# Full adaLN block (linear attention plus sorted top-1 experts) written as a hand-synchronised five-engine kernel

A Trainium2 kernel in raw Bass, reviewed for correctness before it was run.

## The reference

~~~python
import numpy as np
import jax
import jax.numpy as jnp
def _softmax(x, axis=-1):
    return jax.nn.softmax(x, axis=axis)
def _gelu(x):
    return jax.nn.gelu(x, approximate=True)
def _silu(x):
    return jax.nn.silu(x)
def _sigmoid(x):
    return jax.nn.sigmoid(x)
def _layernorm(x, axis=-1, eps=1e-05):
    m = jnp.mean(x, axis=axis, keepdims=True)
    v = jnp.var(x, axis=axis, keepdims=True)
    return (x - m) / jnp.sqrt(v + eps)
def _scatter_add(tgt, idx, src, axis=0):
    return tgt.at[idx].add(src)
def _segment_sum(src, seg, n):
    return jax.ops.segment_sum(src, seg, n)
kernel_name = 'mk_adaln_d1_jaxref_r8_b84751'
def setup_inputs(seed: int=0):
    np.random.seed(seed)
    _w = jnp.asarray
    def _L0_attn_setup():
        import jax, jax.numpy as jnp
        import numpy as np
        import math
        D_MODEL = 128
        NHEAD = 16
        M = 32
        D_K = D_MODEL // NHEAD
        EPS = 1e-06
        def create_orf(key, d_k, m):
            k1, k2 = jax.random.split(key)
            n_blocks = math.ceil(m / d_k)
            blocks = jax.random.normal(k1, (n_blocks, d_k, d_k), dtype=jnp.float32)
            q, _ = jnp.linalg.qr(blocks)
            scale = jnp.linalg.norm(jax.random.normal(k2, (m, d_k), dtype=jnp.float32), axis=1)
            return scale[:, None] * q.reshape(-1, d_k)[:m]
        def feature_map(x, orf):
            m, d_k = orf.shape
            proj = x @ orf.T / d_k ** 0.25
            norm = jnp.sum(x * x, axis=-1, keepdims=True) / (2.0 * math.sqrt(d_k))
            return (jnp.exp(proj - norm) + EPS) / math.sqrt(m)
        key = jax.random.key(seed)
        ks = jax.random.split(key, 10)
        s = 1.0 / math.sqrt(D_MODEL)
        inp = {'x': jax.random.normal(ks[0], (4, 512, D_MODEL), dtype=jnp.float32)}
        names = ['q', 'k', 'v', 'o']
        for i, n in enumerate(names):
            inp[f'W{n}'] = jax.random.uniform(ks[1 + 2 * i], (D_MODEL, D_MODEL), dtype=jnp.float32, minval=-s, maxval=s)
            inp[f'b{n}'] = jax.random.uniform(ks[2 + 2 * i], (D_MODEL,), dtype=jnp.float32, minval=-s, maxval=s)
        inp['orf'] = create_orf(ks[9], D_K, M)
        return inp
    _L0_attn_in = _L0_attn_setup()
    def _L0_ffn_setup():
        import jax, jax.numpy as jnp
        import numpy as np
        B, T, D, DFF, E = (4, 256, 128, 512, 8)
        key = jax.random.key(seed)
        ks = jax.random.split(key, 4)
        s_in = 1.0 / np.sqrt(D)
        s_ff = 1.0 / np.sqrt(DFF)
        return {'x': jax.random.normal(ks[0], (B, T, D), dtype=jnp.float32), 'gate_W': jax.random.normal(ks[1], (D, E), dtype=jnp.float32) * s_in, 'gate_b': jnp.zeros((E,), dtype=jnp.float32), 'W1': jax.random.normal(ks[2], (E, D, DFF), dtype=jnp.float32) * s_in, 'b1': jnp.zeros((E, DFF), dtype=jnp.float32), 'W2': jax.random.normal(ks[3], (E, DFF, D), dtype=jnp.float32) * s_ff, 'b2': jnp.zeros((E, D), dtype=jnp.float32)}
    _L0_ffn_in = _L0_ffn_setup()
    _L0_c = _w((lambda *s: np.random.randn(*s).astype(np.float32) * 0.05)(16, 128))
    _L0_wmod = _w((lambda *s: np.random.randn(*s).astype(np.float32) * 0.05)(128, 6 * 128) * 128 ** (-0.5))
    _d = {'L0_attn_x': _L0_attn_in['x'], 'L0_attn_Wq': _L0_attn_in['Wq'], 'L0_attn_bq': _L0_attn_in['bq'], 'L0_attn_Wk': _L0_attn_in['Wk'], 'L0_attn_bk': _L0_attn_in['bk'], 'L0_attn_Wv': _L0_attn_in['Wv'], 'L0_attn_bv': _L0_attn_in['bv'], 'L0_attn_Wo': _L0_attn_in['Wo'], 'L0_attn_bo': _L0_attn_in['bo'], 'L0_attn_orf': _L0_attn_in['orf'], 'L0_ffn_gate_W': _L0_ffn_in['gate_W'], 'L0_ffn_gate_b': _L0_ffn_in['gate_b'], 'L0_ffn_W1': _L0_ffn_in['W1'], 'L0_ffn_b1': _L0_ffn_in['b1'], 'L0_ffn_W2': _L0_ffn_in['W2'], 'L0_ffn_b2': _L0_ffn_in['b2'], 'L0_c': _L0_c, 'L0_wmod': _L0_wmod}
    _x0 = _d['L0_attn_x']
    _d['L0_attn_x'] = jax.random.normal(jax.random.fold_in(jax.random.key(seed), 1), (16, 512, 128), dtype=_x0.dtype)
    del _x0
    return _d
def reference(L0_attn_x, L0_attn_Wq, L0_attn_bq, L0_attn_Wk, L0_attn_bk, L0_attn_Wv, L0_attn_bv, L0_attn_Wo, L0_attn_bo, L0_attn_orf, L0_ffn_gate_W, L0_ffn_gate_b, L0_ffn_W1, L0_ffn_b1, L0_ffn_W2, L0_ffn_b2, L0_c, L0_wmod):
    def _L0_attn_ref(x, Wq, bq, Wk, bk, Wv, bv, Wo, bo, orf):
        import jax, jax.numpy as jnp
        import numpy as np
        import math
        D_MODEL = 128
        NHEAD = 16
        M = 32
        D_K = D_MODEL // NHEAD
        EPS = 1e-06
        def create_orf(key, d_k, m):
            k1, k2 = jax.random.split(key)
            n_blocks = math.ceil(m / d_k)
            blocks = jax.random.normal(k1, (n_blocks, d_k, d_k), dtype=jnp.float32)
            q, _ = jnp.linalg.qr(blocks)
            scale = jnp.linalg.norm(jax.random.normal(k2, (m, d_k), dtype=jnp.float32), axis=1)
            return scale[:, None] * q.reshape(-1, d_k)[:m]
        def feature_map(x, orf):
            m, d_k = orf.shape
            proj = x @ orf.T / d_k ** 0.25
            norm = jnp.sum(x * x, axis=-1, keepdims=True) / (2.0 * math.sqrt(d_k))
            return (jnp.exp(proj - norm) + EPS) / math.sqrt(m)
        B, L, D = x.shape
        H, dh = (NHEAD, D // NHEAD)
        def split(y):
            return y.reshape(B, L, H, dh).transpose(0, 2, 1, 3).reshape(B * H, L, dh)
        q = feature_map(split(x @ Wq.T + bq), orf)
        k = feature_map(split(x @ Wk.T + bk), orf)
        v = split(x @ Wv.T + bv)
        kv = jnp.einsum('nlm,nld->nmd', k, v)
        ksum = jnp.sum(k, axis=1)
        buf = jnp.concatenate([kv, ksum[..., None]], axis=-1)
        out = jnp.einsum('nlm,nmd->nld', q, buf)
        out = out[..., :-1] / out[..., -1:]
        out = out.reshape(B, H, L, dh).transpose(0, 2, 1, 3).reshape(B, L, D)
        return out @ Wo.T + bo
    def _L0_ffn_ref(x, gate_W, gate_b, W1, b1, W2, b2):
        import jax, jax.numpy as jnp
        import numpy as np
        B, T, D, DFF, E = (4, 256, 128, 512, 8)
        b, t, d = x.shape
        num_experts = gate_W.shape[-1]
        logits = jnp.einsum('btd,de->bte', x, gate_W) + gate_b
        top1 = jnp.argmax(logits, axis=-1).reshape(-1)
        flat_x = x.reshape(b * t, d)
        out = jnp.zeros_like(flat_x)
        for e in range(num_experts):
            mask = (top1 == e).astype(x.dtype)[:, None]
            h = jax.nn.gelu(flat_x * mask @ W1[e] + b1[e], approximate=False)
            out = out + (h @ W2[e] + b2[e]) * mask
        return out.reshape(b, t, d)
    x = L0_attn_x
    mod = (_silu(L0_c) @ L0_wmod).reshape(L0_c.shape[0], 6, 1, -1)
    sa, ca, ga, sb, cb, gb = (mod[:, 0], mod[:, 1], mod[:, 2], mod[:, 3], mod[:, 4], mod[:, 5])
    ga = (2 * (ga >= 0) - 1) * jnp.maximum(jnp.abs(ga), 0.25)
    gb = (2 * (gb >= 0) - 1) * jnp.maximum(jnp.abs(gb), 0.25)
    h = _layernorm(x, axis=-1) * (1 + ca) + sa
    x = x + ga * _L0_attn_ref(h, L0_attn_Wq, L0_attn_bq, L0_attn_Wk, L0_attn_bk, L0_attn_Wv, L0_attn_bv, L0_attn_Wo, L0_attn_bo, L0_attn_orf)
    h = _layernorm(x, axis=-1) * (1 + cb) + sb
    x = x + gb * _L0_ffn_ref(h, L0_ffn_gate_W, L0_ffn_gate_b, L0_ffn_W1, L0_ffn_b1, L0_ffn_W2, L0_ffn_b2)
    return x
_drawn_inputs = setup_inputs
def setup_inputs(seed=0):
    import zlib
    import numpy as np
    out = dict(_drawn_inputs(seed))
    spreads = {'L0_ffn_gate_b': (0.0, 0.1), 'L0_ffn_b1': (0.0, 0.1), 'L0_ffn_b2': (0.0, 0.1)}
    factors = {}
    for name, (base, spread) in spreads.items():
        noise = np.random.default_rng([zlib.crc32(name.encode()), seed]).standard_normal(out[name].shape)
        drawn = base * np.exp(spread * noise) if base else spread * noise
        out[name] = jnp.asarray(drawn.astype(out[name].dtype))
    for name, factor in factors.items():
        out[name] = (out[name] * factor).astype(out[name].dtype)
    return out
~~~

## The kernel

A first version; none has passed the check yet.

The kernel computes the whole block on one core: modulation, layer norm, random-feature attention, a second layer norm and a top-1 mixture of experts. Attention is software-pipelined over 16 batches, with all of x resident in SBUF and one semaphore per producer. Tokens are then counted, scattered by expert into 128-row blocks, run through 72 expert blocks in a four-deep pipeline, gathered back and added to the residual. SBUF is kept in budget by giving dead tensors a second use (`hT`, `den`, `rden`, `qf`, `stack`, part of `h2all`).

~~~python
from contextlib import ExitStack
import numpy as np
import concourse.bass as bass
from concourse import mybir
F32 = mybir.dt.float32
BF16 = mybir.dt.bfloat16
I32 = mybir.dt.int32
ACT = mybir.ActivationFunctionType
ALU = mybir.AluOpType
AX = mybir.AxisListType
B, L, D = 16, 512, 128
NH, DH, M = 16, 8, 32
E, DFF = 8, 512
P = 128
LT = L // P
NT = B * LT
NC = NH * M // P
CW = NC and D // NC
FC = DFF // P
NBLK = NT + E
U = 4
FEPS = 1e-6
LNEPS = 1e-5
GMIN = 0.25
KP = P + 2
ROWS = 4
GA, SB, CB, GB = range(ROWS)
W_QA, W_QB, W_KA, W_KB, W_V, W_O = (i * P for i in range(6))
W_ORF = 6 * P
W_GATE = W_ORF + 2 * P
W_BIAS = W_GATE + CW
W_B1 = W_BIAS + 4
W_CT = W_B1 + E * FC
W_END = W_CT + B
C_ID, C_MASK, C_TRI, C_NORM = 0, P, 2 * P, 3 * P
C_SCAN = C_NORM + 2 * P
C_PREF = C_SCAN + NT * E
C_BLK = C_PREF + E
C_END = C_BLK + NBLK
R_BV, R_BO, R_GB, R_B2 = 0, D, 2 * D, 2 * D + E
R_END = R_B2 + E * D
class Steps:
    def __init__(self, eng, sem, base):
        self.eng, self.sem, self.base, self.n = eng, sem, base, 0
    def mark(self, instruction):
        instruction.then_inc(self.sem, 1)
        self.n += 1
    def wait(self):
        self.eng.wait_ge(self.sem, self.base + self.n)
def build(nc, x, weights, consts, rows, wmod, w1, w2, out):
    xs = nc.dram_tensor("sorted_tokens", [NBLK * P, D], F32).ap()
    ys = nc.dram_tensor("sorted_results", [NBLK * P, D], F32).ap()
    mods = nc.dram_tensor("modulation_rows", [B, ROWS * D], F32).ap()
    with ExitStack() as ctx:
        def sb(name, shape, dt=F32):
            return ctx.enter_context(nc.sbuf_tensor(name, shape, dt))
        def pb(name):
            return ctx.enter_context(nc.psum_tensor(name, [P, 512], F32))
        def sem(name):
            return ctx.enter_context(nc.semaphore(name))
        xall = sb("xall", [P, NT, D])
        h2all = sb("h2all", [P, NT, D])
        modb = sb("modb", [P, B, ROWS, D])
        wsb = sb("wsb", [P, W_END])
        csb = sb("csb", [P, C_END])
        rsb = sb("rsb", [P, R_END])
        w1sb = sb("w1sb", [P, E * DFF])
        w2sb = sb("w2sb", [P, E * DFF])
        feat_w = sb("feat_w", [P, 2 * P])
        ones32 = sb("ones32", [P, CW])
        mhalf = sb("mhalf", [P, LT])
        zeros = sb("zeros", [P, 9 * D])
        wmod_sb = h2all[:, 0:6, :].rearrange("p a b -> p (a b)")
        silu = sb("silu", [P, 3, B])
        modrow = sb("modrow", [B, ROWS, D])
        gsign = sb("gsign", [B, 2, D])
        ca1 = sb("ca1", [P, B])
        sa = sb("sa", [P, B])
        st1 = sb("st1", [P, LT, 6])
        mv1 = sb("mv1", [P, LT, 3])
        ve1 = sb("ve1", [P, LT])
        rstd1 = sb("rstd1", [P, LT])
        st2 = sb("st2", [P, LT, 6])
        mv2 = sb("mv2", [P, LT, 3])
        ve2 = sb("ve2", [P, LT])
        rstd2 = sb("rstd2", [P, LT])
        xn1 = sb("xn1", [P, LT, D])
        xn2 = sb("xn2", [P, LT, D])
        hT = sb("hT", [P, L])
        stack = [sb(f"stack{i}", [P, L]) for i in range(4)]
        v_sb = sb("v_sb", [P, LT, D])
        kf = sb("kf", [P, LT, NC, KP])
        qf = sb("qf", [P, NC, L])
        kvT = sb("kvT", [P, 2 * P])
        kvsum = sb("kvsum", [P, 2])
        kveps = sb("kveps", [P, 2])
        kvm = sb("kvm", [P, 2 * P])
        den = sb("den", [P, L])
        rden = sb("rden", [P, L])
        oT = sb("oT", [P, L])
        wo = sb("wo", [P, D])
        bog = sb("bog", [P, D])
        h2 = sb("h2", [P, LT, D])
        h2T = sb("h2T", [P, L])
        lgT = sb("lgT", [P, P])
        lg = sb("lg", [P, NT, E])
        tri = sb("tri", [P, P], BF16)
        ones_bf = sb("ones_bf", [P, P], BF16)
        top = sb("top", [P, NT])
        rt = [r[:, :].rearrange("p (e t) -> p e t", e=E) for r in (hT, den, rden)]
        oh = sb("oh", [P, E, NT], BF16)
        cnt_f = sb("cnt_f", [P, E])
        cnt_i = sb("cnt_i", [P, E], I32)
        nblk = sb("nblk", [P, E])
        endblk = sb("endblk", [P, E])
        base = sb("base", [P, E])
        slot_f = sb("slot_f", [P, NT])
        slot = sb("slot", [P, NT], I32)
        blk_ge = qf[:, 0:2, :].rearrange("p c l -> p (c l)")[:, 0:NBLK * E].rearrange("p (b e) -> p b e", e=E)
        blk_f = sb("blk_f", [P, NBLK])
        blk_e = sb("blk_e", [P, NBLK], I32)
        xin = [sb(f"xin{u}", [P, D]) for u in range(U)]
        xT = [sb(f"xT{u}", [P, P]) for u in range(2)]
        w1c = [stack[0], stack[1]]
        g = [qf[:, u, :] for u in range(U)]
        yb = [sb(f"yb{u}", [P, D]) for u in range(2)]
        F = [pb("ps_feat0"), pb("ps_feat1")]
        KV, G = pb("ps_kv"), pb("ps_den")
        H, I = pb("ps_out"), pb("ps_gate")
        PJ = [pb("ps_proj0"), pb("ps_proj1")]
        HID = [F[0], F[1], KV, G]
        XT = [H, I]
        Y = PJ
        ident = csb[:, C_ID:C_ID + P]
        mask = csb[:, C_MASK:C_MASK + P]
        s_w = sem("weights_in")
        s_c = sem("consts_in")
        s_r = sem("rows_in")
        s_wm = sem("wmod_in")
        s_w1 = sem("w1_in")
        s_w2 = sem("w2_in")
        s_x = [sem("x_in_even"), sem("x_in_odd")]
        s_mrow = sem("mod_rows_out")
        s_mb = sem("mod_rows_in")
        s_set = sem("setup_step")
        s_pset = sem("pool_setup")
        s_fw = sem("feature_weights")
        s_silue = sem("silu_exp")
        s_silu = sem("silu_ready")
        s_modp = sem("mod_products")
        s_modr = sem("mod_rows_ready")
        s_cols = sem("mod_columns_ready")
        s_zero = sem("sorted_zeroed")
        s_ln1 = sem("ln1_step")
        s_ln2 = sem("ln2_step")
        s_var1 = sem("var1_ready")
        s_var2 = sem("var2_ready")
        s_rstd1 = sem("rstd1_ready")
        s_rstd2 = sem("rstd2_ready")
        s_xn1 = sem("xn1_ready")
        s_xn2 = sem("xn2_ready")
        s_t1 = sem("xn1_transposed")
        s_hT = sem("hT_ready")
        s_proj = sem("projections")
        s_cp = sem("stack_values")
        s_sq = sem("stack_squares")
        s_v = sem("v_ready")
        s_feat = sem("feature_products")
        s_exp = sem("features_ready")
        s_kv = sem("kv_product")
        s_kvs = sem("kv_step")
        s_kvT = sem("kvT_ready")
        s_kvt = sem("kv_transposed")
        s_kvm = sem("kvm_ready")
        s_eps = sem("kveps_ready")
        s_den = sem("den_product")
        s_num = sem("num_product")
        s_denp = sem("den_ready")
        s_rden = sem("rden_ready")
        s_oT = sem("oT_ready")
        s_wo = sem("wo_ready")
        s_bog = sem("bog_ready")
        s_xb = sem("xb_ready")
        s_op = sem("out_product")
        s_x2 = sem("x2_ready")
        s_h2m = sem("h2_scaled")
        s_h2 = sem("h2_ready")
        s_h2t = sem("h2_transposed")
        s_h2T = sem("h2T_ready")
        s_h2c = sem("h2_kept")
        s_lg = sem("gate_product")
        s_lgT = sem("gateT_ready")
        s_lgt = sem("gate_transposed")
        s_lgs = sem("logits_ready")
        s_rt = sem("routing_step")
        s_oh = sem("onehot_ready")
        s_cnt = sem("count_products")
        s_slot = sem("slots_ready")
        s_blk = sem("block_table_ready")
        s_scat = sem("tokens_scattered")
        s_xin = [sem(f"block_in{u}") for u in range(U)]
        s_bt = sem("block_transposed")
        s_bT = sem("block_T_ready")
        s_w1c = sem("w1_copied")
        s_hid = sem("hidden_product")
        s_gelu = sem("hidden_ready")
        s_y = sem("result_product")
        s_yb = sem("result_ready")
        s_yout = [sem("result_out0"), sem("result_out1")]
        s_gath = [sem("gathered_even"), sem("gathered_odd")]
        s_fin = sem("final_step")
        s_scaled = sem("results_scaled")
        s_outr = sem("out_ready")
        s_out = sem("out_stored")
        block = ctx.enter_context(nc.Block())
        def apart(eng):
            eng.wait_ge(s_w, 16)
        def snapped(eng, value):
            return value if isinstance(value, int) else eng.snap(value)
        @block.sync
        def _(sp):
            sp.dma_start(wsb[:], weights).then_inc(s_w, 16)
            sp.dma_start(wmod_sb, wmod).then_inc(s_wm, 16)
            sp.dma_start(csb[:], consts).then_inc(s_c, 16)
            xv = x.rearrange("b (p t) d -> b p t d", t=LT)
            def load_x(b, parity):
                sp.dma_start(xall[:, bass.ds(b * LT, LT), :], xv[bass.ds(b, 1), :, :, :])\
                    .then_inc(s_x[parity], 16)
            load_x(0, 0)
            load_x(1, 1)
            sp.dma_start(rsb[:], rows).then_inc(s_r, 16)
            sp.wait_ge(s_modr, 1)
            sp.dma_start(mods, modrow[:, :, :].rearrange("b r d -> b (r d)")).then_inc(s_mrow, 16)
            sp.wait_ge(s_mrow, 16)
            sp.dma_start(modb[:, :, :, :].rearrange("p b r d -> p (b r d)"),
                         mods.rearrange("b n -> (b n)").unsqueeze(0).to_broadcast([P, B * ROWS * D]))\
                .then_inc(s_mb, 16)
            with sp.Fori(1, B // 2) as i:
                for parity in range(2):
                    sp.wait_ge(s_x[parity], 16 * i)
                    load_x(2 * i + parity, parity)
            sp.wait_ge(s_pset, 2)
            xz = xs.rearrange("(n p r) d -> n p (r d)", p=P, r=9)
            for n in range(NBLK // 9):
                sp.dma_start(xz[n], zeros[:]).then_inc(s_zero, 16)
            sp.dma_start(w1sb[:, :].rearrange("p (e f) -> p e f", e=E), w1.rearrange("e d f -> d e f"))\
                .then_inc(s_w1, 16)
            sp.dma_start(w2sb[:, :].rearrange("p (e c d) -> p e c d", e=E, c=FC),
                         w2.rearrange("e (c p) d -> p e c d", p=P)).then_inc(s_w2, 16)
            xb = xs.rearrange("(n p) d -> n p d", p=P)
            yo = ys.rearrange("(n p) d -> n p d", p=P)
            def load_block(k, u):
                sp.dma_start(xin[u][:], xb[bass.ds(k, 1), :, :].squeeze(0)).then_inc(s_xin[u], 16)
            def store_block(k, u):
                sp.wait_ge(s_yb, k + 1)
                sp.dma_start(yo[bass.ds(k, 1), :, :].squeeze(0), yb[u % 2][:])\
                    .then_inc(s_yout[u % 2], 16)
            sp.wait_ge(s_scat, 16 * NT)
            for u in range(U):
                load_block(u, u)
            def turn(i, first=False, last=False):
                for u in range(U):
                    k = i * U + u
                    if not (first and u < 2):
                        store_block(k - 2, u)
                    if not last:
                        sp.wait_ge(s_bt, k + 1)
                        load_block(k + U, u)
            turn(0, first=True)
            with sp.Fori(1, NBLK // U - 1) as i:
                turn(i)
            turn(NBLK // U - 1, last=True)
            for u in range(2):
                store_block(NBLK - 2 + u, u)
            ov = out.rearrange("b (p t) d -> b p t d", t=LT)
            with sp.Fori(0, B) as b:
                sp.wait_ge(s_outr, b + 1)
                sp.dma_start(ov[bass.ds(b, 1), :, :, :], xall[:, bass.ds(b * LT, LT), :])\
                    .then_inc(s_out, 16)
            sp.wait_ge(s_out, 16 * B)
        @block.gpsimd
        def _(pool):
            g_ = nc.gpsimd
            g_.memset(zeros[:], 0.0).then_inc(s_pset, 1)
            g_.memset(mhalf[:], -0.5).then_inc(s_pset, 1)
            pool.wait_ge(s_pset, 2)
            def rstd(b, which):
                ve, out_, ready, done = ((ve1, rstd1, s_var1, s_rstd1), (ve2, rstd2, s_var2, s_rstd2))[which]
                pool.wait_ge(ready, b + 1)
                g_.tensor_tensor(out_[:], ve[:], mhalf[:], ALU.pow).then_inc(done, 1)
            def gated(b, first=False):
                if not first:
                    apart(pool)
                    pool.wait_ge(s_op, b)
                g_.tensor_tensor(wo[:], wsb[:, W_O:W_O + D], modb[:, bass.ds(b, 1), GA, :].squeeze(1), ALU.mult).then_inc(s_wo, 1)
                if not first:
                    apart(pool)
                    pool.wait_ge(s_xb, b)
                g_.tensor_tensor(bog[:], rsb[:, R_BO:R_BO + D], modb[:, bass.ds(b, 1), GA, :].squeeze(1), ALU.mult).then_inc(s_bog, 1)
                apart(pool)
                pool.wait_ge(s_bog, b + 1)
                pool.wait_ge(s_xn1, b + 1)
                xt = xall[:, bass.ds(b * LT, LT), :]
                g_.tensor_tensor(xt, xt, bog[:, :].unsqueeze(1).to_broadcast([P, LT, D]), ALU.add)\
                    .then_inc(s_xb, 1)
            def experts_input(b):
                apart(pool)
                pool.wait_ge(s_xn2, b + 1)
                pool.wait_ge(s_h2c, b)
                g_.tensor_tensor(h2[:], xn2[:], modb[:, bass.ds(b, 1), CB, :].to_broadcast([P, LT, D]), ALU.mult)\
                    .then_inc(s_h2m, 1)
                apart(pool)
                pool.wait_ge(s_h2m, b + 1)
                g_.tensor_tensor(h2[:], h2[:], modb[:, bass.ds(b, 1), SB, :].to_broadcast([P, LT, D]), ALU.add)\
                    .then_inc(s_h2, 1)
            rstd(0, 0)
            rstd(1, 0)
            pool.wait_ge(s_r, 16)
            pool.wait_ge(s_mb, 16)
            gated(0, first=True)
            with pool.Fori(1, B - 1) as b:
                rstd(b - 1, 1)
                rstd(b + 1, 0)
                experts_input(b - 1)
                gated(b)
            rstd(B - 2, 1)
            experts_input(B - 2)
            gated(B - 1)
            rstd(B - 1, 1)
            experts_input(B - 1)
            pool.wait_ge(s_zero, 16 * (NBLK // 9))
            pool.wait_ge(s_slot, 1)
            pool.wait_ge(s_h2c, B)
            for t in range(NT):
                g_.indirect_dma_start(out=xs, out_offset=bass.IndirectOffsetOnAxis(ap=slot[:, t:t + 1], axis=0),
                                      in_=h2all[:, t, :], in_offset=None).then_inc(s_scat, 16)
            for par in range(2):
                pool.wait_ge(s_yout[par], 16 * (NBLK // 2))
            for t in range(NT):
                bpar = (t // LT) % 2
                if t >= 2 * LT and t % LT == 0:
                    pool.wait_ge(s_gath[bpar], 16 * LT * (t // LT // 2))
                g_.indirect_dma_start(out=h2all[:, t, :], out_offset=None, in_=ys,
                                      in_offset=bass.IndirectOffsetOnAxis(ap=slot[:, t:t + 1], axis=0))\
                    .then_inc(s_gath[bpar], 16)
        @block.scalar
        def _(act):
            a = nc.scalar
            act.wait_ge(s_w, 16)
            a.activation(silu[:, 0, :], wsb[:, W_CT:W_CT + B], ACT.Exp, scale=-1.0).then_inc(s_silue, 1)
            def squares(b, i, first=False):
                act.wait_ge(s_proj, 5 * b + i + 1)
                a.activation(stack[i][64:128, :], PJ[i % 2][64:128, :], ACT.Square,
                             bias=wsb[64:128, W_BIAS + i:W_BIAS + i + 1]).then_inc(s_sq, 1)
            def feature(b, j):
                act.wait_ge(s_feat, 2 * NC * b + j + 1)
                src = F[j % 2][:, :]
                if j < LT:
                    dst, src = kf[:, j, :, 0:P], src.rearrange("p (c m) -> p c m", c=NC)
                else:
                    dst = qf[:, j - LT, :]
                a.activation(dst, src, ACT.Exp).then_inc(s_exp, 1)
            def keep_h2(b):
                a.activation(h2all[:, bass.ds(b * LT, LT), :], h2[:], ACT.Copy).then_inc(s_h2c, 1)
            def batch(b, first=False, last=False):
                for j in range(2 * NC):
                    feature(b, j)
                if not first:
                    act.wait_ge(s_h2t, b)
                    a.activation(h2T[:], I[:], ACT.Copy).then_inc(s_h2T, 1)
                    keep_h2(b - 1)
                act.wait_ge(s_kvt, b + 1)
                a.activation(kvm[:], G[:, 0:2 * P], ACT.Copy).then_inc(s_kvm, 1)
                if not last:
                    squares(b + 1, 0)
                    squares(b + 1, 1)
                act.wait_ge(s_den, b + 1)
                act.wait_ge(s_eps, b + 1)
                a.activation(den[:], G[:], ACT.Identity, bias=kveps[:, 1:2]).then_inc(s_denp, 1)
                if not last:
                    squares(b + 1, 2)
                    squares(b + 1, 3)
            for i in range(4):
                squares(0, i)
            batch(0, first=True)
            with act.Fori(1, B - 1) as b:
                batch(b)
            batch(B - 1, last=True)
            act.wait_ge(s_h2t, B)
            a.activation(h2T[:], I[:], ACT.Copy).then_inc(s_h2T, 1)
            keep_h2(B - 1)
            act.wait_ge(s_blk, 1)
            with act.Fori(0, NBLK // U) as i:
                for u in range(U):
                    e = act.value_load(blk_e[0:1, bass.ds(i * U + u, 1)], min_val=0, max_val=E - 1)
                    act.wait_ge(s_hid, i * U + u + 1)
                    for c in range(FC):
                        ins = a.activation(g[u][:, c * P:(c + 1) * P], HID[u][:, c * P:(c + 1) * P], ACT.Gelu,
                                           bias=wsb[:, bass.ds(e * FC + (W_B1 + c), 1)])
                    ins.then_inc(s_gelu, 1)
        @block.vector
        def _(dve):
            v = nc.vector
            v.memset(ones32[:], 1.0).then_inc(s_set, 1)
            v.memset(kf[:, :, :, P:KP], FEPS).then_inc(s_set, 1)
            v.memset(ones_bf[:], 1.0).then_inc(s_set, 1)
            dve.wait_ge(s_silue, 1)
            v.tensor_scalar(silu[:, 1, :], silu[:, 0, :], 1.0, None, ALU.add).then_inc(s_set, 1)
            dve.wait_ge(s_set, 4)
            v.reciprocal(silu[:, 2, :], silu[:, 1, :]).then_inc(s_set, 1)
            dve.wait_ge(s_set, 5)
            v.tensor_tensor(silu[:, 0, :], silu[:, 2, :], wsb[:, W_CT:W_CT + B], ALU.mult).then_inc(s_silu, 1)
            dve.wait_ge(s_c, 16)
            v.scalar_tensor_tensor(out=feat_w[:], in0=wsb[:, W_ORF:W_ORF + 2 * P], scalar=float(DH ** -0.25),
                                   in1=csb[:, C_NORM:C_NORM + 2 * P], op0=ALU.mult, op1=ALU.add).then_inc(s_fw, 1)
            v.tensor_copy(tri[:], csb[:, C_TRI:C_TRI + P]).then_inc(s_fw, 1)
            dve.wait_ge(s_modp, 1)
            v.tensor_copy(sa[:], F[0][:, 0:B])
            v.tensor_scalar(ca1[:], F[0][:, B:2 * B], 1.0, None, ALU.add).then_inc(s_cols, 1)
            v.tensor_copy(modrow[:, SB, :], I[0:B, 0:D])
            v.tensor_scalar(modrow[:, CB, :], I[0:B, D:2 * D], 1.0, None, ALU.add)
            gates = [(n, row, src[0:B, 2 * D:3 * D]) for n, (row, src) in enumerate(((GA, H), (GB, I)))]
            for n, row, gate in gates:
                ins = v.tensor_scalar(gsign[:, n, :], gate, 0.0, 2.0, ALU.is_ge, ALU.mult)
            ins.then_inc(s_set, 1)
            dve.wait_ge(s_set, 6)
            v.tensor_scalar(gsign[:, :, :], gsign[:, :, :], -1.0, None, ALU.add).then_inc(s_set, 1)
            dve.wait_ge(s_set, 7)
            for n, row, gate in gates:
                ins = v.tensor_tensor(modrow[:, row, :], gate, gsign[:, n, :], ALU.mult)
            ins.then_inc(s_set, 1)
            dve.wait_ge(s_set, 8)
            for n, row, gate in gates:
                ins = v.scalar_tensor_tensor(out=modrow[:, row, :], in0=modrow[:, row, :], scalar=GMIN,
                                             in1=gsign[:, n, :], op0=ALU.max, op1=ALU.mult)
            ins.then_inc(s_modr, 1)
            def stats(b, which):
                st, mv, ve, step, ready = ((st1, mv1, ve1, s_ln1, s_var1), (st2, mv2, ve2, s_ln2, s_var2))[which]
                s = Steps(dve, step, 3 * b)
                for t in range(LT):
                    ins = v.bn_stats(st[:, t, :], xall[:, bass.ds(b * LT + t, 1), :].squeeze(1))
                s.mark(ins)
                s.wait()
                v.tensor_tensor(mv[:, :, 0:2], st[:, :, 1:3], st[:, :, 4:6], ALU.add)
                s.mark(v.tensor_tensor(mv[:, :, 2], st[:, :, 1], st[:, :, 4], ALU.subtract))
                s.wait()
                v.tensor_scalar(mv[:, :, 0], mv[:, :, 0], 0.5, None, ALU.mult)
                v.tensor_scalar(mv[:, :, 1], mv[:, :, 1], 1.0 / D, LNEPS, ALU.mult, ALU.add)
                s.mark(v.tensor_tensor(mv[:, :, 2], mv[:, :, 2], mv[:, :, 2], ALU.mult))
                s.wait()
                v.scalar_tensor_tensor(out=ve[:], in0=mv[:, :, 2], scalar=0.25, in1=mv[:, :, 1],
                                       op0=ALU.mult, op1=ALU.add).then_inc(ready, 1)
            def normalise(b, which, first=False):
                mv, rstd, xn, rdy, done = ((mv1, rstd1, xn1, s_rstd1, s_xn1), (mv2, rstd2, xn2, s_rstd2, s_xn2))[which]
                dve.wait_ge(rdy, b + 1)
                if not first:
                    dve.wait_ge(s_h2m if which else s_t1, b)
                for t in range(LT):
                    ins = v.tensor_scalar(xn[:, t, :], xall[:, bass.ds(b * LT + t, 1), :].squeeze(1), mv[:, t, 0:1],
                                          rstd[:, t:t + 1], ALU.subtract, ALU.mult)
                ins.then_inc(done, 1)
            def modulate(b):
                dve.wait_ge(s_t1, b + 1)
                v.tensor_scalar(hT[:], H[:], ca1[:, bass.ds(b, 1)], sa[:, bass.ds(b, 1)], ALU.mult, ALU.add)\
                    .then_inc(s_hT, 1)
            def values(b, i):
                dve.wait_ge(s_proj, 5 * b + i + 1)
                v.tensor_scalar(stack[i][0:64, :], PJ[i % 2][0:64, :], wsb[0:64, W_BIAS + i:W_BIAS + i + 1], None,
                                ALU.add).then_inc(s_cp, 1)
            def v_values(b):
                dve.wait_ge(s_proj, 5 * b + 5)
                v.tensor_tensor(v_sb[:], PJ[0][:, :].rearrange("p (t d) -> p t d", t=LT),
                                rsb[:, R_BV:R_BV + D].unsqueeze(1).to_broadcast([P, LT, D]), ALU.add).then_inc(s_v, 1)
            def kv_values(b, first=False):
                dve.wait_ge(s_kv, b + 1)
                if not first:
                    dve.wait_ge(s_denp, b)
                v.scalar_tensor_tensor(out=kvT[:, 0:P], in0=KV[:, 0:P], scalar=KV[:, P:P + 1], in1=mask,
                                       op0=ALU.add, op1=ALU.mult, accum_out=kvsum[:, 0:1])
                v.scalar_tensor_tensor(out=kvT[:, P:2 * P], in0=KV[:, 256:256 + P], scalar=float(L * FEPS), in1=mask,
                                       op0=ALU.add, op1=ALU.mult, accum_out=kvsum[:, 1:2]).then_inc(s_kvT, 1)
                dve.wait_ge(s_kvT, b + 1)
                v.tensor_scalar(kveps[:], kvsum[:], FEPS, None, ALU.mult).then_inc(s_eps, 1)
            def attention(b):
                dve.wait_ge(s_denp, b + 1)
                v.reciprocal(rden[:], den[:]).then_inc(s_rden, 1)
                dve.wait_ge(s_rden, b + 1)
                dve.wait_ge(s_num, b + 1)
                v.scalar_tensor_tensor(out=oT[:], in0=KV[:], scalar=kveps[:, 0:1], in1=rden[:],
                                       op0=ALU.add, op1=ALU.mult).then_inc(s_oT, 1)
            def residual(b):
                dve.wait_ge(s_op, b + 1)
                dve.wait_ge(s_xb, b + 1)
                xt = xall[:, bass.ds(b * LT, LT), :]
                v.tensor_tensor(xt, H[:, :].rearrange("p (t d) -> p t d", t=LT), xt, ALU.add).then_inc(s_x2, 1)
                value = snapped(dve, b + 1)
                apart(dve)
                dve.wait_ge(s_x2, value)
            def gateT(b):
                dve.wait_ge(s_lg, b + 1)
                v.tensor_copy(lgT[:], I[:, 0:P]).then_inc(s_lgT, 1)
            def logits(b):
                dve.wait_ge(s_lgt, b + 1)
                v.tensor_copy(lg[:, bass.ds(b * LT, LT), :],
                              I[:, P:2 * P].rearrange("p (t c) -> p t c", t=LT)[:, :, 0:E]).then_inc(s_lgs, 1)
            def batch(b, x_turn, first=False, last=False, parity=0):
                if not first:
                    residual(b - 1)
                    stats(b - 1, 1)
                if not last:
                    value = snapped(dve, 16 * x_turn)
                    apart(dve)
                    dve.wait_ge(s_x[parity], value)
                    stats(b + 1, 0)
                if not first:
                    normalise(b - 1, 1, first=isinstance(b, int) and b == 1)
                if not last:
                    normalise(b + 1, 0)
                    modulate(b + 1)
                kv_values(b, first)
                if not last:
                    values(b + 1, 0)
                    values(b + 1, 1)
                attention(b)
                if not last:
                    values(b + 1, 2)
                    values(b + 1, 3)
                    v_values(b + 1)
                if not first:
                    gateT(b - 1)
                    logits(b - 1)
            dve.wait_ge(s_x[0], 16)
            stats(0, 0)
            normalise(0, 0, first=True)
            dve.wait_ge(s_cols, 1)
            modulate(0)
            for i in range(4):
                values(0, i)
            dve.wait_ge(s_r, 16)
            v_values(0)
            batch(0, 1, first=True, parity=1)
            batch(1, 2, parity=0)
            with dve.Fori(1, B // 2 - 1) as i:
                batch(2 * i, i + 1, parity=1)
                batch(2 * i + 1, i + 2, parity=0)
            batch(B - 2, B // 2, parity=1)
            batch(B - 1, None, last=True)
            residual(B - 1)
            stats(B - 1, 1)
            normalise(B - 1, 1)
            gateT(B - 1)
            logits(B - 1)
            s = Steps(dve, s_rt, 0)
            def step(ins):
                s.mark(ins)
                s.wait()
            lgv = lg[:, :, :].rearrange("p t e -> p e t")
            te = [r.rearrange("p e t -> p t e") for r in rt]
            eb = lambda r: r.unsqueeze(1).to_broadcast([P, E, NT])
            tb = lambda r: r.unsqueeze(2).to_broadcast([P, E, NT])
            dve.wait_ge(s_lgs, B)
            step(v.tensor_tensor(rt[0], lgv, tb(rsb[:, R_GB:R_GB + E]), ALU.add))
            step(v.tensor_reduce(out=top[:], in_=te[0], op=ALU.max, axis=AX.X))
            step(v.tensor_tensor(rt[1], rt[0], eb(top[:, :]), ALU.is_ge))
            step(v.tensor_tensor(rt[2], rt[1], tb(csb[:, C_PREF:C_PREF + E]), ALU.mult))
            step(v.tensor_reduce(out=top[:], in_=te[2], op=ALU.max, axis=AX.X))
            v.tensor_tensor(oh[:], rt[2], eb(top[:, :]), ALU.is_equal).then_inc(s_oh, 1)
            dve.wait_ge(s_cnt, 1)
            step(v.tensor_copy(rt[0], F[1][:, :].rearrange("p (e t) -> p e t", e=E)))
            step(v.tensor_tensor_scan(out=rt[1].rearrange("p e t -> p (e t)"),
                                      data0=csb[:, C_SCAN:C_SCAN + NT * E],
                                      data1=rt[0].rearrange("p e t -> p (e t)"), initial=0.0,
                                      op0=ALU.mult, op1=ALU.add))
            step(v.tensor_scalar(cnt_f[:], rt[1][:, :, NT - 1], float(P - 1), None, ALU.add))
            step(v.tensor_copy(cnt_i[:], cnt_f[:]))
            step(v.tensor_scalar(cnt_i[:], cnt_i[:], P.bit_length() - 1, None, ALU.arith_shift_right))
            step(v.tensor_copy(nblk[:], cnt_i[:]))
            step(v.tensor_tensor_scan(out=endblk[:], data0=ones32[:, 0:E], data1=nblk[:], initial=0.0,
                                      op0=ALU.mult, op1=ALU.add))
            step(v.tensor_tensor(base[:], endblk[:], nblk[:], ALU.subtract))
            step(v.tensor_scalar(base[:], base[:], float(P), None, ALU.mult))
            step(v.tensor_tensor(rt[1], rt[1], rt[0], ALU.subtract))
            step(v.tensor_tensor(rt[1], F[0][:, :].rearrange("p (e t) -> p e t", e=E), rt[1], ALU.add))
            step(v.tensor_tensor(rt[1], rt[1], tb(base[:, :]), ALU.add))
            step(v.tensor_tensor(rt[2], rt[1], oh[:], ALU.mult))
            step(v.tensor_reduce(out=slot_f[:], in_=te[2], op=ALU.add, axis=AX.X))
            v.tensor_copy(slot[:], slot_f[:]).then_inc(s_slot, 1)
            step(v.tensor_tensor(blk_ge, csb[:, C_BLK:C_BLK + NBLK].unsqueeze(2).to_broadcast([P, NBLK, E]),
                                 endblk[:, :].unsqueeze(1).to_broadcast([P, NBLK, E]), ALU.is_ge))
            step(v.tensor_reduce(out=blk_f[:], in_=blk_ge, op=ALU.add, axis=AX.X))
            step(v.tensor_scalar(blk_f[:], blk_f[:], float(E - 1), None, ALU.min))
            v.tensor_copy(blk_e[:], blk_f[:]).then_inc(s_blk, 1)
            dve.wait_ge(s_blk, 1)
            dve.wait_ge(s_w1, 16)
            def expert_of(k):
                return dve.value_load(blk_e[0:1, bass.ds(k, 1)], min_val=0, max_val=E - 1)
            def copy_w1(k, u, first=False):
                e = expert_of(k)
                if not first:
                    apart(dve)
                    dve.wait_ge(s_hid, k - 1)
                v.tensor_copy(w1c[u % 2][:], w1sb[:, bass.ds(e * DFF, DFF)]).then_inc(s_w1c, 1)
            def copy_xT(k, u):
                dve.wait_ge(s_bt, k + 1)
                v.tensor_copy(xT[u % 2][:], XT[u % 2][:, 0:P]).then_inc(s_bT, 1)
            def turn(i, first=False, last=False):
                for u in range(U):
                    k = i * U + u
                    if not (last and u == U - 1):
                        copy_w1(k + 1, u + 1, first=first and u == 0)
                        copy_xT(k + 1, u + 1)
                    if not (first and u < 2):
                        e = expert_of(k - 2)
                        dve.wait_ge(s_y, k - 1)
                        if not (first and u < 4):
                            dve.wait_ge(s_yout[u % 2], 16 * (i * (U // 2) + u // 2 - 1))
                        v.tensor_tensor(yb[u % 2][:], Y[u % 2][:, 0:D],
                                        rsb[:, bass.ds(e * D + R_B2, D)], ALU.add).then_inc(s_yb, 1)
            copy_w1(0, 0, first=True)
            copy_xT(0, 0)
            turn(0, first=True)
            with dve.Fori(1, NBLK // U - 1) as i:
                turn(i)
            turn(NBLK // U - 1, last=True)
            for u in range(2):
                k = NBLK - 2 + u
                dve.wait_ge(s_y, k + 1)
                dve.wait_ge(s_yout[u], 16 * (k // 2))
                v.tensor_tensor(yb[u][:], Y[u][:, 0:D], rsb[:, bass.ds(expert_of(k) * D + R_B2, D)], ALU.add)\
                    .then_inc(s_yb, 1)
            def final(b, parity, gathers):
                ht = h2all[:, bass.ds(b * LT, LT), :]
                xt = xall[:, bass.ds(b * LT, LT), :]
                dve.wait_ge(s_gath[parity], 16 * LT * gathers)
                v.tensor_tensor(ht, ht, modb[:, bass.ds(b, 1), GB, :].to_broadcast([P, LT, D]), ALU.mult)\
                    .then_inc(s_scaled, 1)
                dve.wait_ge(s_scaled, b + 1)
                v.tensor_tensor(xt, xt, ht, ALU.add).then_inc(s_outr, 1)
            with dve.Fori(0, B // 2) as i:
                final(2 * i, 0, i + 1)
                final(2 * i + 1, 1, i + 1)
        @block.tensor
        def _(pe):
            mm, tr = nc.tensor.matmul, nc.tensor.transpose
            pe.wait_ge(s_silu, 1)
            pe.wait_ge(s_wm, 16)
            sc = silu[:, 0, :]
            mm(H[0:B, 0:3 * D], sc, wmod_sb[:, 0:3 * D], start=True, stop=True)
            mm(I[0:B, 0:3 * D], sc, wmod_sb[:, 3 * D:6 * D], start=True, stop=True)
            mm(F[0][:, 0:B], wmod_sb[:, 0:D], sc, start=True, stop=True)
            mm(F[0][:, B:2 * B], wmod_sb[:, D:2 * D], sc, start=True, stop=True).then_inc(s_modp, 1)
            def transpose_xn(b, first=False):
                pe.wait_ge(s_xn1, b + 1)
                if not first:
                    pe.wait_ge(s_x2, b - 1)
                for t in range(LT):
                    ins = tr(H[:, t * P:(t + 1) * P], xn1[:, t, :], ident)
                ins.then_inc(s_t1, 1)
            def project(b, i, first=False):
                if i == 0:
                    pe.wait_ge(s_hT, b + 1)
                    if not first:
                        pe.wait_ge(s_v, b)
                elif i == 1 and not first:
                    pe.wait_ge(s_cp, 4 * b)
                    pe.wait_ge(s_sq, 4 * b)
                elif i >= 2:
                    pe.wait_ge(s_cp, 4 * b + i - 1)
                    pe.wait_ge(s_sq, 4 * b + i - 1)
                if i < 4:
                    mm(PJ[i % 2][:, :], wsb[:, i * P:(i + 1) * P], hT[:], start=True, stop=True).then_inc(s_proj, 1)
                else:
                    for t in range(LT):
                        ins = mm(PJ[0][:, t * P:(t + 1) * P], hT[:, t * P:(t + 1) * P], wsb[:, W_V:W_V + D],
                                 start=True, stop=True)
                    ins.then_inc(s_proj, 1)
            def feature(b, j, first=False):
                if not (first and j < 2):
                    pe.wait_ge(s_exp, 2 * NC * b + j - 1)
                if j == 0:
                    pe.wait_ge(s_cp, 4 * b + 4)
                    pe.wait_ge(s_sq, 4 * b + 4)
                ps = F[j % 2]
                if j < LT:
                    for half in range(2):
                        ins = mm(ps[:, half * 2 * P:(half + 1) * 2 * P], stack[2 + half][:, j * P:(j + 1) * P],
                                 feat_w[:], start=True, stop=True)
                else:
                    c = j - LT
                    ins = mm(ps[:, :], feat_w[:, (c % 2) * P:(c % 2 + 1) * P], stack[c // 2][:], start=True, stop=True)
                ins.then_inc(s_feat, 1)
            def kv_product(b, first=False):
                pe.wait_ge(s_exp, 2 * NC * b + LT)
                pe.wait_ge(s_v, b + 1)
                if not first:
                    pe.wait_ge(s_oT, b)
                for t in range(LT):
                    for c in range(NC):
                        mm(KV[c * CW:(c + 1) * CW, 0:P + 1], v_sb[:, t, c * CW:(c + 1) * CW], kf[:, t, c, 0:P + 1],
                           start=(t == 0), stop=(t == LT - 1))
                for t in range(LT):
                    for c in range(NC):
                        ins = mm(KV[c * CW:(c + 1) * CW, 256:256 + P], ones32[:], kf[:, t, c, 0:P],
                                 start=(t == 0), stop=(t == LT - 1))
                ins.then_inc(s_kv, 1)
            def kv_transpose(b, first=False):
                pe.wait_ge(s_kvT, b + 1)
                for n in range(2):
                    ins = tr(G[:, n * P:(n + 1) * P], kvT[:, n * P:(n + 1) * P], ident)
                ins.then_inc(s_kvt, 1)
            def attend(b):
                pe.wait_ge(s_kvm, b + 1)
                pe.wait_ge(s_exp, 2 * NC * (b + 1))
                for c in range(NC):
                    ins = mm(G[c * CW:(c + 1) * CW, :], kvm[:, P + c * CW:P + (c + 1) * CW], qf[:, c, :],
                             start=True, stop=True)
                ins.then_inc(s_den, 1)
                for c in range(NC):
                    ins = mm(KV[c * CW:(c + 1) * CW, :], kvm[:, c * CW:(c + 1) * CW], qf[:, c, :],
                             start=True, stop=True)
                ins.then_inc(s_num, 1)
            def out_project(b, last=False):
                pe.wait_ge(s_oT, b + 1)
                pe.wait_ge(s_wo, b + 1)
                if not last:
                    pe.wait_ge(s_hT, b + 2)
                for t in range(LT):
                    ins = mm(H[:, t * P:(t + 1) * P], oT[:, t * P:(t + 1) * P], wo[:], start=True, stop=True)
                ins.then_inc(s_op, 1)
            def transpose_h2(b, first=False):
                pe.wait_ge(s_h2, b + 1)
                if not first:
                    pe.wait_ge(s_lgs, b)
                for t in range(LT):
                    ins = tr(I[:, t * P:(t + 1) * P], h2[:, t, :], ident)
                ins.then_inc(s_h2t, 1)
            def gate(b):
                pe.wait_ge(s_h2T, b + 1)
                for t in range(LT):
                    ins = mm(I[t * CW:(t + 1) * CW, 0:P], wsb[:, W_GATE:W_GATE + CW], h2T[:, t * P:(t + 1) * P],
                             start=True, stop=True)
                ins.then_inc(s_lg, 1)
            def gate_transpose(b):
                pe.wait_ge(s_lgT, b + 1)
                tr(I[:, P:2 * P], lgT[:], ident).then_inc(s_lgt, 1)
            def batch(b, first=False, last=False):
                for j in range(LT + 2):
                    feature(b, j, first)
                if not last:
                    transpose_xn(b + 1, first)
                kv_product(b, first)
                feature(b, LT + 2)
                feature(b, LT + 3)
                if not first:
                    transpose_h2(b - 1, isinstance(b, int) and b == 1)
                kv_transpose(b, first)
                if not last:
                    project(b + 1, 0)
                    project(b + 1, 1)
                attend(b)
                if not last:
                    project(b + 1, 2)
                    project(b + 1, 3)
                    project(b + 1, 4)
                if not first:
                    gate(b - 1)
                out_project(b, last)
                if not first:
                    gate_transpose(b - 1)
            pe.wait_ge(s_modr, 1)
            pe.wait_ge(s_fw, 2)
            pe.wait_ge(s_set, 3)
            transpose_xn(0, first=True)
            for i in range(5):
                project(0, i, first=True)
            batch(0, first=True)
            with pe.Fori(1, B - 1) as b:
                batch(b)
            batch(B - 1, last=True)
            transpose_h2(B - 1)
            gate(B - 1)
            gate_transpose(B - 1)
            pe.wait_ge(s_oh, 1)
            ohv = oh[:, :, :].rearrange("p e t -> p (e t)")
            mm(F[0][:, :], tri[:], ohv, start=True, stop=True)
            mm(F[1][:, :], ones_bf[:], ohv, start=True, stop=True).then_inc(s_cnt, 1)
            pe.wait_ge(s_blk, 1)
            pe.wait_ge(s_w2, 16)
            def transpose_block(k, u, loads):
                pe.wait_ge(s_xin[u % U], 16 * loads)
                tr(XT[u % 2][:, 0:P], xin[u % U][:], ident).then_inc(s_bt, 1)
            def hidden(k, u):
                pe.wait_ge(s_w1c, k + 1)
                pe.wait_ge(s_bT, k + 1)
                for c in range(FC):
                    ins = mm(HID[u][:, c * P:(c + 1) * P], w1c[u % 2][:, c * P:(c + 1) * P], xT[u % 2][:],
                             start=True, stop=True)
                ins.then_inc(s_hid, 1)
            def second(k, u, early=False):
                e = pe.value_load(blk_e[0:1, bass.ds(k, 1)], min_val=0, max_val=E - 1)
                pe.wait_ge(s_gelu, k + 1)
                if not early:
                    pe.wait_ge(s_yb, k - 1)
                for c in range(FC):
                    ins = mm(Y[u % 2][:, 0:D], g[u][:, c * P:(c + 1) * P], w2sb[:, bass.ds(e * DFF + c * D, D)],
                             start=(c == 0), stop=(c == FC - 1))
                ins.then_inc(s_y, 1)
            def turn(i, first=False, last=False):
                for u in range(U):
                    k = i * U + u
                    if not (last and u == U - 1):
                        transpose_block(k + 1, u + 1, i + 1 + (u + 1) // U)
                    hidden(k, u)
                    if not (first and u < 2):
                        second(k - 2, (u - 2) % U, early=first)
            transpose_block(0, 0, 1)
            turn(0, first=True)
            with pe.Fori(1, NBLK // U - 1) as i:
                turn(i)
            turn(NBLK // U - 1, last=True)
            for u in range(2):
                second(NBLK - 2 + u, U - 2 + u)
def program(nc, ins, outs):
    build(nc, *ins, *outs)
_OUT = (B, L, D)
def _constants():
    c = np.zeros((P, C_END), np.float32)
    p = np.arange(P)
    c[:, C_ID:C_ID + P] = np.eye(P)
    c[:, C_MASK:C_MASK + P] = (p[:, None] % CW) // DH == p[None, :] // M
    c[:, C_TRI:C_TRI + P] = p[:, None] < p[None, :]
    for r in range(64):
        head = r // DH
        c[64 + r, C_NORM + head * M:C_NORM + (head + 1) * M] = -1.0 / (2.0 * DH ** 0.5)
    scan = np.ones((E, NT), np.float32)
    scan[:, 0] = 0.0
    c[:, C_SCAN:C_SCAN + NT * E] = scan.reshape(-1)
    c[:, C_PREF:C_PREF + E] = np.arange(E, 0, -1)
    c[:, C_BLK:C_BLK + NBLK] = np.arange(NBLK)
    return c
def kernel(L0_attn_x, L0_attn_Wq, L0_attn_bq, L0_attn_Wk, L0_attn_bk, L0_attn_Wv, L0_attn_bv, L0_attn_Wo,
           L0_attn_bo, L0_attn_orf, L0_ffn_gate_W, L0_ffn_gate_b, L0_ffn_W1, L0_ffn_b1, L0_ffn_W2, L0_ffn_b2,
           L0_c, L0_wmod):
    import concourse.bacc as bacc
    from concourse.bass_utils import run_bass_kernel_spmd
    a = lambda t: np.asarray(t)
    w = np.zeros((P, W_END), np.float32)
    wq, wk = a(L0_attn_Wq).T, a(L0_attn_Wk).T
    bq, bk = a(L0_attn_bq), a(L0_attn_bk)
    for n, (m, bias) in enumerate(((wq, bq), (wk, bk))):
        for half in range(2):
            cols, at = slice(64 * half, 64 * half + 64), (2 * n + half) * P
            w[:, at:at + 64] = m[:, cols]
            w[:, at + 64:at + P] = m[:, cols]
            w[0:64, W_BIAS + 2 * n + half] = bias[cols]
            w[64:, W_BIAS + 2 * n + half] = bias[cols]
    w[:, W_V:W_V + D] = a(L0_attn_Wv).T
    w[:, W_O:W_O + D] = a(L0_attn_Wo).T
    for head in range(64 // DH):
        w[head * DH:(head + 1) * DH, W_ORF + head * M:W_ORF + (head + 1) * M] = a(L0_attn_orf).T
    w[:, W_GATE:W_GATE + E] = a(L0_ffn_gate_W)
    w[:, W_B1:W_B1 + E * FC] = a(L0_ffn_b1).reshape(E * FC, P).T
    w[:, W_CT:W_CT + B] = a(L0_c).T
    rows = np.concatenate([a(L0_attn_bv), a(L0_attn_bo), a(L0_ffn_gate_b), a(L0_ffn_b2).reshape(-1)])
    rows = np.ascontiguousarray(np.broadcast_to(rows, (P, R_END)))
    ins = {"x": a(L0_attn_x), "weights": w, "consts": _constants(), "rows": rows, "wmod": a(L0_wmod),
           "w1": a(L0_ffn_W1), "w2": a(L0_ffn_W2)}
    nc = bacc.Bacc("TRN2", target_bir_lowering=False, num_devices=1)
    arrays = {f"in_{n}": np.ascontiguousarray(v) for n, v in ins.items()}
    aps = [nc.dram_tensor(n, v.shape, mybir.dt.from_np(v.dtype), kind="ExternalInput").ap()
           for n, v in arrays.items()]
    out = nc.dram_tensor("out", _OUT, F32, kind="ExternalOutput").ap()
    program(nc, aps, [out])
    r = run_bass_kernel_spmd(nc, [arrays], core_ids=[0])
    return r.results[0]["out"]
~~~

## The check

The check is the build for the chip, then a run in the instruction-level simulator with its race detector on. The run must end, and the outputs must be finite and agree with the reference within bounds. The ways it can end:

A. it passes
B. a data race: two accesses to the same memory (SBUF, PSUM or DRAM) that nothing orders, a PSUM bank conflict among them
C. a semaphore race: a wait that different increments can meet, or an increment or clear that is not ordered with a wait and can change what the wait sees
D. deadlock or hang: instructions wait on each other for ever, whether the build finds the cycle, the simulator stops, or the run times out
E. NaN or inf turns up in an output or on the way
F. wrong values: finite, but they differ from the reference by more than the check allows
G. a read of memory that was never written or still holds another tile's data, or an access out of bounds
H. the build refuses the kernel: no space, an operand or instruction that the hardware rules do not allow, or a check of the builder such as low-precision accumulation
I. the chip stops the program with an error

## The review, before the run

**Space.** The SBUF tensors sum to about 211,024 bytes per partition. The Trainium skill's SBUF page gives roughly 208 KiB usable, which is 212,992 bytes. It fits with under 2 KB left, enough for rounding of the small tensors. PSUM is eight tensors of one bank each, exactly full. There are about 85 semaphores.

**PSUM, attention loop.**
- `PJ`: DVE reads partitions 0:64 and ACT reads 64:128 of the same bank at once. These are different quadrants, which the Trainium skill's PSUM page allows. Reuse waits on both `s_cp` and `s_sq` (i=1: `4*b`; i>=2: `4*b+i-1`), or on `s_v` for i=0.
- `H`: `transpose_xn(b+1)` waits `s_x2 >= b`, and `out_project(b)` waits `s_hT >= b+2`. The last `out_project` has neither wait. Its `s_oT >= 16` still comes after `residual(14)` in DVE order, so it is covered.
- `KV`: `kv_product` waits `s_oT >= b`, and `attend` follows `s_kvT`. The second `start` in the bank clears bits but keeps data, and the first group has finished. Interleaved groups over `c` lie in separate quadrants.
- `G`: the transposes follow `s_kvT`, which DVE raises only after `s_denp >= b`. `attend` follows `s_kvm`.
- `I`: the chain `s_h2t`, `s_h2T`, `s_lg`, `s_lgT`, `s_lgt`, `s_lgs` orders every step.
- `F`: feature j waits `s_exp >= 8b+j-1`, which is the exp of feature j-2.

**SBUF reuse.** `stack` is rewritten only after `s_proj`, which PE raises after all features of the previous batch. `wo` is guarded by `s_op`, `bog` by `s_xb`, and `h2` by `s_h2c` (ACT kept it only after the PE transpose). `xn1` is guarded by `s_t1` and `xn2` by `s_h2m`. `oT` is rewritten after `residual(b-1)` waited on `s_op`. `rt`, `blk_ge` and `g` reuse tensors whose last readers precede through `s_proj`, `s_rden`, `s_op`, `s_num` and `s_blk`.

**Deadlock.** In batch b, DVE reaches `normalise` after Pool's two `rstd` calls, and PE reaches `transpose_xn` after six features. `attention(b)` needs only `project(b+1,0..1)` and `attend(b)`, both issued earlier. Pool's `gated(b)` needs `s_op >= b` from the previous batch. Prologue and epilogue counts also match: x turns are 1,2,...,8 per parity, and `s_exp` ends at 128.

**Expert pipeline.** Block k+1 waits `s_xin` for `i+1+(u+1)//4` loads, ending at 18 loads per slot. Result r waits `16*(r//2)` on `s_yout`, so each store semaphore has one DMA in flight. `HID[u]` is reused at k after `second(k-4)` waited on gelu. `w1c` and `xT` wait `s_hid >= k-1`. Pool waits 16*36 per parity before gathering. `s_scat` and `s_zero` are waited only at their totals, 1024 and 128.

**Values.** The bn_stats halves combine as (M2e+M2o)/128 + ((me-mo)/2)^2. The epsilon terms of both feature maps are restored through column P of `kf`, `L*FEPS` and `kveps`; the 1/sqrt(M) cancels. Gate signs and the 0.25 floor match. The argmax tie rule prefers the lowest index. Slots are exclusive prefix counts plus a block base. At most 71 blocks are used, and the padding is zeroed by `xz`. Exact Gelu matches `approximate=False`. A routing flip needs a logit gap near fp32 rounding, unlikely over 8192 tokens.

**Initialisation.** `modb`, `kf[..., P:KP]`, `feat_w` and `xs` are all written before use. Where `wsb`, `modb` or `csb` has no direct wait, ordering is transitive through `s_silue`, `s_xb` and `s_fw`.

**Least trusted.** The builder-facing forms come first. `xv[bass.ds(b, 1), :, :, :]` keeps its unit dimension against a three-dimensional tile. Register-addressed pointer scalars appear in `ca1[:, bass.ds(b, 1)]` and the gelu bias. Pool also uses `ALU.pow`. After those come the 64 concurrent scatters into `xs`. Their rows are disjoint, so they race only if the detector treats each one as writing the whole tensor. No line shows any of these refused.

Chances: A 0.66, B 0.09, C 0.03, D 0.04, E 0.01, F 0.05, G 0.02, H 0.09, I 0.01.

Forecast: A

## The result

The version passed the check.

## Why

No earlier try and no run with a part left out is shown, so the result says only that the whole program passed. The reasons below come from the code; every slip named is not run.

**PSUM bank shared by two readers.** DVE reads `PJ[i % 2][0:64, :]` while ACT reads `PJ[i % 2][64:128, :]`. These are different quadrants of one bank. Before PE writes that bank again for `i >= 2`, it waits on both `pe.wait_ge(s_cp, 4 * b + i - 1)` and `pe.wait_ge(s_sq, 4 * b + i - 1)`. The ACT squares of batch b+1 come after `s_kvm` in ACT order, so `attend` does not imply them. Without the `s_sq` wait, PE could write under ACT's read.

**Two sums in the bank `KV`.** The value sums and the ones sums use separate `t` loops. Inside one loop, the four values of `c` write four different quadrants. If the two loops were merged, the second group's `start` would clear the bits after the first group's `t = 0`. On a chip, that group's `t = 1` would then overwrite its partial sum, giving wrong values without an error.

**Banks `H`, `KV` and `G`.** Several guards here are doubled. `out_project(b)` waits on `s_oT`, and PE program order carries that forward, past DVE's read of `KV` and ACT's read of `G`. In DVE order, `residual(b - 1)` precedes `normalise(b + 1, 0)` and `modulate(b + 1)` precedes `attention(b)`. The waits on `s_x2` and `s_hT` in front of the `H` writes therefore have a second path.

**Order of the Pool stream.** In the loop, Pool issues `rstd(b - 1, 1)`, `rstd(b + 1, 0)`, `experts_input(b - 1)` and `gated(b)`. Had `experts_input(b - 1)` stood first, it would be the waiter and the later `rstd(b - 1, 1)` the holder. It would wait for `s_xn2`, DVE's `normalise(b - 1, 1)` would wait for `s_rstd2`, and that increment would sit behind the waiter in Pool's own stream.

**DMA semaphores.** `s_x`, `s_xin` and `s_yout` have one transfer in flight each. Result r waits for `16*(r//2)`, which covers every earlier store from the same buffer. `s_zero` and `s_scat` are waited only at their totals, 128 and 1024. `s_gath` is waited at partial values by `final`, and that is sound because of `pool.wait_ge(s_gath[bpar], 16 * LT * (t // LT // 2))`. Before a batch's four gathers, all earlier batches of that parity have landed. Without the hold, later gathers could fill the count while an earlier one was still missing.

**Reuse of `h2all`.** The gathers overwrite the rows that the scatters read. The path is scatter, `s_scat`, block loads, results, and then the full `s_yout` counts that Pool waits for.

**Numbers.** Counts of at most 128 per column and slots below 72 x 128 = 9216 are exact in fp32. Slots are unique, padding rows of `xs` are zeroed first, and at most 71 of the 72 blocks hold tokens. The feature epsilon is restored through column P of `kf`, through `L * FEPS`, and through `kveps`.

**Not settled.** The pass does not show by what rule the race detector accepts 64 indirect scatters to one tensor. It does not show how close the closest pair of gate logits came, or which of the doubled waits are needed.

## On a chip

The Trainium skill's ScalarE activation page measures Exp up to 165 ULP off, and nothing shown says whether the simulator models that. On a chip a token whose top two gate logits nearly tie could therefore go to another expert. The code's reliance on simultaneous ACT and DVE reads in different quadrants of `PJ` agrees with measured chip behaviour, but no chip run is shown.

## The review in hindsight

The forecast was right. The step that decided it was following each bank and shared buffer to the wait that frees it, with counts: "`PJ`: DVE reads partitions 0:64 and ACT reads 64:128", the `s_exp` count of feature j-2, and `16*(r//2)` on `s_yout`. The SBUF sum of 211,024 bytes also closed the space question with a number.

There is one real gap. The review noted that `s_scat` and `s_zero` are "waited only at their totals", but never examined `s_gath`, the one pair of semaphores that carries several transfers at once and is waited at partial values. "Pool waits 16*36 per parity before gathering" covers the start of the gathers, not the counts inside them. The hold in Pool's gather loop closes the matter, and the review could have quoted it.

The chance kept for H rested on forms such as `xv[bass.ds(b, 1), :, :, :]` and `ALU.pow`, and that for B partly on the scatters into `xs`. The pass shows that build and race detector accepted them in this program.

## What to carry to other kernels

In a hand-synchronised kernel, list every DMA semaphore that is waited at less than its final total, and check that no later transfer on it can start before the earlier count has been reached. When two engines can read one PSUM bank at the same time, require that they use different quadrants and that the next matmul waits for both. Let one accumulation group in a bank and quadrant finish before another there issues its `start`, because the second `start` clears the bits of the first. Check each engine's program order as well as its waits, since that order together with the waits can supply guards, and can create a cycle.
